# A change to a kernel

A Trainium2 kernel in Tile. Each change is traced through the code before it is run; then its result is given, and at the end why.

## The kernel

This version passes the check below.

~~~python
from contextlib import ExitStack
import concourse.bass as bass
import concourse.tile as tile
from concourse import mybir
from concourse.bass import ts
from concourse.masks import make_identity
from concourse._compat import with_exitstack
F32 = mybir.dt.float32
AF = mybir.ActivationFunctionType
ALU = mybir.AluOpType
AX = mybir.AxisListType
P = 128
EPS = 1e-5
NEG = -1e30
@with_exitstack
def kernel_body(ctx: ExitStack, tc: tile.TileContext, a: dict, out: bass.AP):
    nc = tc.nc
    x = a["x"]
    B, T, D = x.shape
    NT = B * T
    KC = D // P
    SUP = 512
    NS = NT // SUP
    Q = SUP // P
    GRP = 2048
    NG = NT // GRP
    GB = GRP // T
    SG = GRP // SUP
    H1 = a["W1T"].shape[1]
    HC = H1 // P
    NL = a["WihT"].shape[0]
    G4 = a["WihT"].shape[2]
    NM = G4 // P
    assert T == 64 and D == 256 and NT % GRP == 0
    def rows(t):
        return t.rearrange("b t d -> (b t) d").rearrange("(s q p) d -> s p q d", p=P, q=Q)
    x_r, out_r = rows(x), rows(out)
    const = ctx.enter_context(tc.tile_pool(name="const", bufs=1))
    psum = ctx.enter_context(tc.tile_pool(name="psum", bufs=8, space=bass.MemoryType.PSUM))
    dram = ctx.enter_context(tc.tile_pool(name="dram", bufs=1, space=bass.MemoryType.DRAM))
    hpool = ctx.enter_context(tc.tile_pool(name="hpool", bufs=1))
    def other_end(name, bufs):
        scope = ExitStack()
        return scope, scope.enter_context(tc.tile_pool(name=name, bufs=bufs, side="right"))
    last, hlast = other_end("hlast", 1)
    lstm_weights, lw = other_end("lw", 2)
    graph_weights, first = other_end("first", 1)
    def bank():
        return psum.tile([P, 512], F32, tag="ps", name="ps")
    def load_const(name, src, shape, pool=const):
        t = pool.tile(shape, F32, tag=name, name=name)
        nc.scalar.dma_start(t, src)
        return t
    def row_bcast(name, src, n, pool=const):
        t = pool.tile([P, n], F32, tag=name, name=name)
        nc.scalar.dma_start(t, bass.AP(tensor=src.tensor, offset=src.offset, ap=[[0, P], [1, n]]))
        return t
    def weight(name, src, pool=const):
        k, m = src.shape
        return load_const(name, src.rearrange("(c p) m -> p c m", p=P), [P, k // P, m], pool)
    ident = const.tile([P, P], F32, tag="ident", name="ident")
    make_identity(nc, ident)
    ones = const.tile([P, P], F32, tag="ones", name="ones")
    nc.gpsimd.memset(ones, 1.0)
    mhalf = const.tile([P, 8], F32, tag="mhalf", name="mhalf")
    nc.gpsimd.memset(mhalf, -0.5)
    def block_diag(name, src):
        t = const.tile([P, P], F32, tag=name, name=name)
        nc.vector.memset(t, 0.0)
        for r in range(0, P, T):
            nc.scalar.dma_start(t[r : r + T, r : r + T], src)
        return t
    adj_bd = block_diag("adj_bd", a["adj"])
    adjT_bd = block_diag("adjT_bd", a["adjT"])
    wg0 = weight("wg0", a["Wg0"], first)
    bg0 = row_bcast("bg0", a["bg0"], D, first)
    wg1 = weight("wg1", a["Wg1"], first)
    bg1 = load_const("bg1", a["bg1"], [P, KC], first)
    bih = load_const("bih", a["bih"], [P, NL, NM])
    bhh = load_const("bhh", a["bhh"], [P, NL, NM])
    w1 = weight("w1", a["W1T"])
    w2 = weight("w2", a["W2T"])
    bn1 = load_const("bn1", a["bn1"], [P, 3, HC])
    bn2 = load_const("bn2", a["bn2"], [P, 3, KC])
    wqk = const.tile([P, KC, D], F32, tag="wqk", name="wqk")
    wvo = const.tile([P, KC, D], F32, tag="wvo", name="wvo")
    lbias = const.tile([P, NL, NM], F32, tag="lbias", name="lbias")
    nc.vector.tensor_add(lbias, bih, bhh)
    rs_col = const.tile([P, 1], F32, tag="rs_col", name="rs_col")
    nc.vector.reduce_sum(rs_col, adj_bd, axis=AX.X)
    rsb = first.tile([P, D], F32, tag="rsb", name="rsb")
    nc.vector.tensor_scalar_mul(rsb, bg0, rs_col)
    rs_row = first.tile([P, P], F32, tag="rs_row", name="rs_row")
    ps = bank()
    nc.tensor.matmul(ps[:, :P], ones, adjT_bd, start=True, stop=True)
    nc.vector.tensor_copy(rs_row, ps[:, :P])
    ahT = const.tile([P, P], F32, tag="ahT", name="ahT")
    scr = first.tile([P, P], F32, tag="scr", name="scr")
    deg = const.tile([P, 4], F32, tag="deg", name="deg")
    nc.vector.tensor_add(scr, adj_bd, ident)
    nc.vector.reduce_sum(deg[:, 0:1], scr, axis=AX.X)
    nc.vector.tensor_mul(scr, scr, ident)
    nc.vector.reduce_sum(deg[:, 1:2], scr, axis=AX.X)
    nc.vector.tensor_add(ahT, adjT_bd, ident)
    nc.vector.reduce_sum(deg[:, 2:3], ahT, axis=AX.X)
    nc.vector.tensor_add(deg[:, 0:1], deg[:, 0:1], deg[:, 2:3])
    nc.vector.tensor_sub(deg[:, 0:1], deg[:, 0:1], deg[:, 1:2])
    nc.gpsimd.tensor_tensor(deg[:, 3:4], deg[:, 0:1], mhalf[:, 0:1], ALU.pow)
    dd = first.tile([P, P], F32, tag="dd", name="dd")
    nc.vector.tensor_scalar_mul(dd, ident, deg[:, 3:4])
    ps = bank()
    nc.tensor.matmul(ps[:, :P], ones, dd, start=True, stop=True)
    nc.vector.scalar_tensor_tensor(ahT, ahT, deg[:, 3:4], ps[:, :P], op0=ALU.mult, op1=ALU.mult)
    adj3 = const.tile([P, 3, P], F32, tag="adj3", name="adj3")
    nc.vector.tensor_mul(adj3[:, 0, :], adjT_bd, ident)
    nc.gpsimd.affine_select(adj3[:, 1, :], adjT_bd, pattern=[[-1, P]], base=0, channel_multiplier=1,
                            compare_op=ALU.is_gt, fill=0.0)
    nc.gpsimd.affine_select(adj3[:, 2, :], adjT_bd, pattern=[[1, P]], base=0, channel_multiplier=-1,
                            compare_op=ALU.is_gt, fill=0.0)
    smask = const.tile([P, P], F32, tag="smask", name="smask")
    nc.gpsimd.affine_select(smask, adj_bd, pattern=[[-1, P]], base=0, channel_multiplier=1,
                            compare_op=ALU.is_ge, fill=NEG)
    nc.vector.memset(smask[T:P, 0:T], NEG)
    def bcast_q(t):
        return t[:, None, :].to_broadcast([P, Q, t.shape[1]])
    def layernorm_relu(pool, src, tag="ln_h", bufs=None):
        st = pool.tile([P, Q, 6], F32, tag="ln_st", name="ln_st")
        mv = pool.tile([P, Q, 2], F32, tag="ln_mv", name="ln_mv")
        rn = pool.tile([P, 2, Q], F32, tag="ln_rn", name="ln_rn")
        h = pool.tile([P, Q, D], F32, tag=tag, name=tag, bufs=bufs)
        for q in range(Q):
            nc.vector.bn_stats(st[:, q, :], src[:, q, :])
            nc.vector.bn_aggr(mv[:, q, :], st[:, q, :])
        nc.vector.tensor_scalar_add(rn[:, 0, :], mv[:, :, 1], EPS)
        nc.gpsimd.tensor_tensor(rn[:, 0, :], rn[:, 0, :], mhalf[:, :Q], ALU.pow)
        nc.vector.scalar_tensor_tensor(rn[:, 1, :], mv[:, :, 0], -1.0, rn[:, 0, :],
                                       op0=ALU.mult, op1=ALU.mult)
        for q in range(Q):
            nc.scalar.activation(h[:, q, :], src[:, q, :], AF.Relu,
                                 bias=rn[:, 1, q : q + 1], scale=rn[:, 0, q : q + 1])
        return h
    def aggregate(pool, h, mT, tag):
        g = pool.tile([P, KC, SUP], F32, tag=tag, name=tag)
        for c in range(KC):
            p_ = bank()
            for q in range(Q):
                nc.tensor.matmul(p_[:, ts(q, P)], h[:, q, ts(c, P)], mT, start=True, stop=True)
            nc.vector.tensor_copy(g[:, c, :], p_)
        return g
    def to_token_major(src, add, dst):
        for q2 in range(0, Q, 2):
            p_ = bank().rearrange("p (q d) -> p q d", q=2)
            for q in range(2):
                for c in range(KC):
                    nc.tensor.transpose(p_[:, q, ts(c, P)], src(c, q2 + q), ident)
            nc.vector.tensor_add(dst[:, q2 : q2 + 2, :], add[:, q2 : q2 + 2, :], p_)
    hbuf = [(hpool if g < NG else hlast).tile([P, KC, GRP], F32, tag=f"hT{g}", name=f"hT{g}")
            for g in range(NG + 1)]
    hT = hbuf[1:]
    def place(s):
        return hbuf[s // SG], (s % SG) * SUP
    def graphs(s, c):
        v = hT[s // SG][:, c, :].rearrange("p (t b) -> p b t", b=GB)
        b = (s % SG) * (SUP // T)
        return v[:, b : b + SUP // T, :]
    def pipelined(gens, skew):
        gens, live, r = list(gens), [], 0
        with tc.manual_schedule():
            while gens or live:
                if gens and r % skew == 0:
                    live.insert(0, gens.pop(0))
                live = [g for g in live if next(g, "end") != "end"]
                r += 1
    with tc.tile_pool(name="pa", bufs=2) as pa, tc.tile_pool(name="pax", bufs=3) as pax:
        def graph_part(s):
            xt = pax.tile([P, Q, D], F32, tag="xt", name="xt")
            nc.sync.dma_start(xt, x_r[s])
            h = layernorm_relu(pa, xt)
            yield
            g0 = aggregate(pa, h, adjT_bd, "g0")
            yield
            h1 = pa.tile([P, Q, D], F32, tag="h1", name="h1")
            for q2 in range(0, Q, 2):
                p_ = bank().rearrange("p (q d) -> p q d", q=2)
                for q in range(2):
                    for c in range(KC):
                        nc.tensor.matmul(p_[:, q, :], g0[:, c, ts(q2 + q, P)], wg0[:, c, :],
                                         start=(c == 0), stop=(c == KC - 1))
                nc.vector.tensor_add(h1[:, q2 : q2 + 2, :], p_,
                                     rsb[:, None, :].to_broadcast([P, 2, D]))
            nc.scalar.activation(h1, h1, AF.Relu)
            yield
            g1 = aggregate(pa, h1, adjT_bd, "g1")
            yield
            for o in range(KC):
                p_ = bank()
                for c in range(KC):
                    nc.tensor.matmul(p_, wg1[:, c, ts(o, P)], g1[:, c, :],
                                     start=(c == 0), stop=(c == KC - 1))
                t = pa.tile([P, SUP], F32, tag="h2", name="h2")
                nc.vector.scalar_tensor_tensor(
                    t.rearrange("p (q n) -> p q n", q=Q), bcast_q(rs_row), bg1[:, o : o + 1],
                    p_.rearrange("p (q n) -> p q n", q=Q), op0=ALU.mult, op1=ALU.add)
                nc.scalar.activation(graphs(s, o), t.rearrange("p (b t) -> p b t", t=T), AF.Relu)
            yield
        pipelined(map(graph_part, range(NS)), 1)
    graph_weights.close()
    with tc.tile_pool(name="wt", bufs=1) as wt:
        wqkv = wt.tile([P, KC, 3 * D], F32, tag="wqkv", name="wqkv")
        nc.scalar.dma_start(wqkv, a["Wqkv"].rearrange("(c p) m -> p c m", p=P))
        wo = wt.tile([P, KC, D], F32, tag="wo", name="wo")
        nc.scalar.dma_start(wo, a["Wo"].rearrange("(c p) m -> p c m", p=P))
        wT = wt.tile([P, 3 * KC, D], F32, tag="wT", name="wT")
        for k in range(3):
            p_ = bank().rearrange("p (d c) -> p d c", d=KC)
            for d in range(KC):
                for c in range(KC):
                    nc.tensor.transpose(p_[:, d, ts(c, P)], wqkv[:, c, ts(k * KC + d, P)], ident)
            nc.vector.tensor_copy(wT[:, k * KC : (k + 1) * KC, :], p_)
        for left, right, to in ((0, wT[:, KC : 2 * KC, :], wqk), (2, wo, wvo)):
            p_ = bank().rearrange("p (c m) -> p c m", c=KC)
            for c in range(KC):
                for d in range(KC):
                    nc.tensor.matmul(p_[:, c, :], wT[:, left * KC + d, ts(c, P)], right[:, d, :],
                                     start=(d == 0), stop=(d == KC - 1))
            nc.vector.tensor_copy(to, p_)
    with tc.tile_pool(name="lg", bufs=2) as lg, \
            tc.tile_pool(name="lh", bufs=3) as lh:
        for p in range(1, NL + 1):
            l = p - 1
            wih = lw.tile([P, KC, G4], F32, tag="wih", name="wih")
            nc.sync.dma_start(wih, a["WihT"][l].rearrange("(c p) m -> p c m", p=P))
            whh = None
            if p > 1:
                whh = lw.tile([P, KC, G4], F32, tag="whh", name="whh")
                nc.sync.dma_start(whh, a["WhhT"][l].rearrange("(c p) m -> p c m", p=P))
            nw = T // p
            per = 512 // GB
            nblk = -(-nw // per)
            cut = [i * nw // nblk for i in range(nblk + 1)]
            blocks = [(g, w0, w1 - w0) for g in range(NG) for w0, w1 in zip(cut, cut[1:])]
            def cols(blk, c, j):
                g, w0, n = blk
                v = hT[g][:, c, :].rearrange("p (t b) -> p t b", b=GB)
                return v[:, w0 * p + j : (w0 + n - 1) * p + j + 1 : p, :]
            def step(blk, j, state):
                last = j == p - 1
                N = blk[2] * GB
                gate = {}
                for name, gi, fn in (("i", 0, AF.Sigmoid), ("g", 2, AF.Tanh),
                                     ("f", 1, AF.Sigmoid), ("o", 3, AF.Sigmoid)):
                    if name == "f" and j == 0:
                        continue
                    gt = lg.tile([P, KC, 512], F32, tag=f"g{name}", name=f"g{name}")
                    gate[name] = gt
                    for hc in range(KC):
                        m = gi * KC + hc
                        p_ = bank()
                        ops = [(wih, cols(blk, c, j), c) for c in range(KC)]
                        if j > 0:
                            ops += [(whh, state["h"][:, c, :N], c) for c in range(KC)]
                        for n, (w, r, c) in enumerate(ops):
                            o_ = p_[:, :N]
                            if n < KC:
                                o_ = o_.rearrange("p (w b) -> p w b", b=GB)
                            nc.tensor.matmul(o_, w[:, c, ts(m, P)], r,
                                             start=(n == 0), stop=(n == len(ops) - 1))
                        nc.scalar.activation(gt[:, hc, :N], p_[:, :N], fn,
                                             bias=lbias[:, l, m : m + 1])
                i_, g_, o_ = (gate[k][:, :, :N] for k in "igo")
                if j == 0:
                    cell = lg.tile([P, KC, 512], F32, tag="cell", name="cell")
                    state["c"] = cell
                    c_ = cell[:, :, :N]
                    nc.vector.tensor_mul(c_, i_, g_)
                else:
                    c_ = state["c"][:, :, :N]
                    nc.vector.tensor_mul(i_, i_, g_)
                    nc.vector.tensor_mul(c_, gate["f"][:, :, :N], c_)
                    nc.vector.tensor_add(c_, c_, i_)
                nc.scalar.activation(g_, c_, AF.Tanh)
                if not last:
                    hn = lh.tile([P, KC, 512], F32, tag="hn", name="hn")
                    nc.vector.tensor_mul(hn[:, :, :N], o_, g_)
                    state["h"] = hn
                else:
                    for c in range(KC):
                        nc.vector.tensor_mul(
                            cols(blk, c, j),
                            gate["o"][:, c, :N].rearrange("p (w b) -> p w b", b=GB),
                            gate["g"][:, c, :N].rearrange("p (w b) -> p w b", b=GB))
            for k in range(0, len(blocks), 2):
                pair = [(blk, {}) for blk in blocks[k : k + 2]]
                for j in range(p):
                    for blk, state in pair:
                        step(blk, j, state)
    lstm_weights.close()
    x1d = [dram.tile([P, Q, D], F32, tag=f"x1d{s}", name=f"x1d{s}") for s in range(NS)]
    def bn_coeffs(pool, stats, nch, prm, name):
        mv = pool.tile([P, nch, 2], F32, tag=f"{name}mv", name=f"{name}mv")
        co = const.tile([P, 3, nch], F32, tag=f"{name}co", name=f"{name}co")
        for c in range(nch):
            nc.vector.bn_aggr(mv[:, c, :], stats[:, c, :, :].rearrange("p s k -> p (s k)"))
        nc.vector.tensor_scalar_add(co[:, 2, :], mv[:, :, 1], EPS)
        nc.gpsimd.tensor_tensor(co[:, 2, :], co[:, 2, :], mhalf[:, :nch], ALU.pow)
        nc.vector.tensor_mul(co[:, 0, :], co[:, 2, :], prm[:, 1, :])
        nc.vector.tensor_mul(co[:, 1, :], mv[:, :, 0], co[:, 0, :])
        nc.vector.tensor_sub(co[:, 1, :], prm[:, 2, :], co[:, 1, :])
        return co
    with tc.tile_pool(name="pz", bufs=1) as pz:
        zb = [pz.tile([P, HC - KC, SUP], F32, tag=f"z{s}", name=f"z{s}") for s in range(NS)]
        st1 = pz.tile([P, HC, NS, 6], F32, tag="st1", name="st1")
        st2 = pz.tile([P, KC, NS, 6], F32, tag="st2", name="st2")
        def zslot(s, c):
            g, c0 = place(s)
            return g[:, c, c0 : c0 + SUP] if c < KC else zb[s][:, c - KC, :]
        def first_product(s, pb, pbx):
            xt = pbx.tile([P, Q, D], F32, tag="xt", name="xt")
            nc.sync.dma_start(xt, x_r[s])
            hs = pb.tile([P, KC, SUP], F32, tag="hs", name="hs")
            for c in range(KC):
                nc.gpsimd.tensor_copy(hs[:, c, :].rearrange("p (b t) -> p b t", t=T), graphs(s, c))
            x1 = pbx.tile([P, Q, D], F32, tag="x1", name="x1")
            yield
            to_token_major(lambda c, q: hs[:, c, ts(q, P)], xt, x1)
            nc.sync.dma_start(x1d[s], x1)
            h = layernorm_relu(pb, x1)
            yield
            ag = aggregate(pb, h, ahT, "ag")
            yield
            for o in range(HC):
                p_ = bank()
                for c in range(KC):
                    nc.tensor.matmul(p_, w1[:, c, ts(o, P)], ag[:, c, :],
                                     start=(c == 0), stop=(c == KC - 1))
                z = zslot(s, o)
                nc.scalar.activation(z, p_, AF.Identity, bias=bn1[:, 0, o : o + 1])
                nc.vector.bn_stats(st1[:, o, s, :], z)
            yield
        with tc.tile_pool(name="pb", bufs=2) as pb, tc.tile_pool(name="pbx", bufs=2) as pbx:
            pipelined((first_product(s, pb, pbx) for s in range(NS)), 1)
        last.close()
        late = ctx.enter_context(tc.tile_pool(name="late", bufs=1, side="right"))
        wl2 = [weight(f"wl2_{k}", a["W"][k], late) for k in range(3)]
        bl2 = row_bcast("bl2", a["bias"], D, late)
        co1 = bn_coeffs(pz, st1, HC, bn1, "bn1")
        def second_product(s):
            for c in range(HC):
                z = zslot(s, c)
                nc.scalar.activation(z, z, AF.Relu, bias=co1[:, 1, c : c + 1],
                                     scale=co1[:, 0, c : c + 1])
            yield
            acc = []
            for o in range(KC):
                p_ = bank()
                acc.append(p_)
                for c in range(HC):
                    nc.tensor.matmul(p_, w2[:, c, ts(o, P)], zslot(s, c),
                                     start=(c == 0), stop=(c == HC - 1))
            for o in range(KC):
                y = zslot(s, o)
                nc.vector.tensor_scalar_add(y, acc[o], bn2[:, 0, o : o + 1])
                nc.vector.bn_stats(st2[:, o, s, :], y)
            yield
        pipelined(map(second_product, range(NS)), 1)
        co2 = bn_coeffs(pz, st2, KC, bn2, "bn2")
    with tc.tile_pool(name="pc", bufs=2) as pc, tc.tile_pool(name="pc1", bufs=1) as pc1:
        def rest(s):
            g, c0 = place(s)
            x1 = pc.tile([P, Q, D], F32, tag="x1", name="x1")
            nc.sync.dma_start(x1, x1d[s])
            y = g[:, :, c0 : c0 + SUP]
            for c in range(KC):
                nc.vector.tensor_scalar(y[:, c, :], y[:, c, :], co2[:, 0, c : c + 1],
                                        co2[:, 1, c : c + 1], op0=ALU.mult, op1=ALU.add)
            yield
            x2 = pc.tile([P, Q, D], F32, tag="x2", name="x2")
            to_token_major(lambda c, q: y[:, c, ts(q, P)], x1, x2)
            h = layernorm_relu(pc, x2)
            nc.gpsimd.tensor_add(x2, x2, bcast_q(bl2))
            yield
            ag = pc1.tile([P, KC, 3, SUP], F32, tag="ag3", name="ag3")
            for c in range(KC):
                for q2 in range(0, Q, 2):
                    half = [bank()[:, : 6 * T].rearrange("p (q k n) -> p q k n", q=2, k=3)
                            for _ in range(2)]
                    for q in range(2):
                        for b in range(2):
                            r = slice(b * T, (b + 1) * T)
                            nc.tensor.matmul(half[b][:, q], h[r, q2 + q, ts(c, P)], adj3[r, :, r],
                                             start=True, stop=True)
                    for b in range(2):
                        copy = nc.vector.tensor_copy if b else nc.scalar.copy
                        to = ag[:, c, :, q2 * P : (q2 + 2) * P].rearrange("p k (q n) -> p q k n", q=2)
                        copy(to[:, :, :, b * T : (b + 1) * T], half[b])
            yield
            x3 = pc.tile([P, Q, D], F32, tag="x3", name="x3", bufs=4)
            for q2 in range(0, Q, 2):
                p_ = bank().rearrange("p (q d) -> p q d", q=2)
                for q in range(2):
                    for n in range(3 * KC):
                        c, k = divmod(n, 3)
                        nc.tensor.matmul(p_[:, q, :], ag[:, c, k, ts(q2 + q, P)], wl2[k][:, c, :],
                                         start=(n == 0), stop=(n == 3 * KC - 1))
                nc.vector.tensor_add(x3[:, q2 : q2 + 2, :], x2[:, q2 : q2 + 2, :], p_)
            h = layernorm_relu(pc, x3, "ln_h3", 4)
            yield
            h3T = pc.tile([P, KC, SUP], F32, tag="h3T", name="h3T")
            for c in range(KC):
                p_ = bank()
                for q in range(Q):
                    nc.tensor.transpose(p_[:, ts(q, P)], h[:, q, ts(c, P)], ident)
                nc.vector.tensor_copy(h3T[:, c, :], p_)
            yield
            qk = pc1.tile([P, KC, SUP], F32, tag="qk", name="qk")
            for o in range(KC):
                p_ = bank()
                for c in range(KC):
                    nc.tensor.matmul(p_, wqk[:, c, ts(o, P)], h3T[:, c, :],
                                     start=(c == 0), stop=(c == KC - 1))
                nc.scalar.copy(qk[:, o, :], p_)
            yield
            p_ = bank()
            for q in range(Q):
                for c in range(KC):
                    nc.tensor.matmul(p_[:, ts(q, P)], qk[:, c, ts(q, P)], h3T[:, c, ts(q, P)],
                                     start=(c == 0), stop=(c == KC - 1))
            sc = pc1.tile([P, Q, P], F32, tag="sc", name="sc")
            nc.vector.scalar_tensor_tensor(sc, p_.rearrange("p (q n) -> p q n", q=Q), D ** -0.5,
                                           bcast_q(smask), op0=ALU.mult, op1=ALU.add)
            mx = pc.tile([P, 3, Q], F32, tag="mx", name="mx", bufs=3)
            nc.vector.tensor_reduce(mx[:, 0, :], sc, AX.X, ALU.max, negate=True)
            for q in range(Q):
                nc.scalar.activation(sc[:, q, :], sc[:, q, :], AF.Exp, bias=mx[:, 0, q : q + 1],
                                     accum_out=mx[:, 1, q : q + 1])
            nc.vector.reciprocal(mx[:, 2, :], mx[:, 1, :])
            yield
            p_ = bank()
            for q in range(Q):
                nc.tensor.transpose(p_[:, ts(q, P)], sc[:, q, :], ident)
            eT = pc1.tile([P, SUP], F32, tag="eT", name="eT")
            nc.vector.tensor_copy(eT, p_)
            yield
            yT = pc1.tile([P, KC, SUP], F32, tag="yT", name="yT")
            for c in range(KC):
                p_ = bank()
                for q in range(Q):
                    nc.tensor.matmul(p_[:, ts(q, P)], h[:, q, ts(c, P)], eT[:, ts(q, P)],
                                     start=True, stop=True)
                nc.scalar.copy(yT[:, c, :], p_)
            yield
            for q2 in range(0, Q, 2):
                p_ = bank().rearrange("p (q d) -> p q d", q=2)
                for q in range(2):
                    for c in range(KC):
                        nc.tensor.matmul(p_[:, q, :], yT[:, c, ts(q2 + q, P)], wvo[:, c, :],
                                         start=(c == 0), stop=(c == KC - 1))
                for q in range(2):
                    nc.vector.scalar_tensor_tensor(x3[:, q2 + q, :], p_[:, q, :],
                                                   mx[:, 2, q2 + q : q2 + q + 1],
                                                   x3[:, q2 + q, :], op0=ALU.mult, op1=ALU.add)
            nc.sync.dma_start(out_r[s], x3)
            yield
        pipelined(map(rest, range(NS)), 2)
def kernel(x, adj, L0_gnn_Wg0, L0_gnn_bg0, L0_gnn_Wg1, L0_gnn_bg1, L0_gnn_Wih, L0_gnn_Whh,
           L0_gnn_bih, L0_gnn_bhh, L1_gnn_W1, L1_gnn_b1, L1_gnn_g1, L1_gnn_be1, L1_gnn_W2,
           L1_gnn_b2, L1_gnn_g2, L1_gnn_be2, L2_gnn_W, L2_gnn_bias, L3_gnn_Wqkv, L3_gnn_Wo):
    import numpy as np
    import concourse.bacc as bacc
    from concourse.bass_utils import run_bass_kernel_spmd as run
    def cols(v):
        v = np.asarray(v)
        v = v.reshape(*v.shape[:-1], -1, P)
        return np.moveaxis(v, -1, 0)
    laid = {
        "x": x, "adj": adj, "adjT": np.asarray(adj).T,
        "Wg0": L0_gnn_Wg0, "bg0": L0_gnn_bg0, "Wg1": L0_gnn_Wg1, "bg1": cols(L0_gnn_bg1),
        "WihT": np.asarray(L0_gnn_Wih).transpose(0, 2, 1),
        "WhhT": np.asarray(L0_gnn_Whh).transpose(0, 2, 1),
        "bih": cols(L0_gnn_bih), "bhh": cols(L0_gnn_bhh),
        "W1T": np.asarray(L1_gnn_W1).T, "W2T": np.asarray(L1_gnn_W2).T,
        "bn1": cols(np.stack([L1_gnn_b1, L1_gnn_g1, L1_gnn_be1])),
        "bn2": cols(np.stack([L1_gnn_b2, L1_gnn_g2, L1_gnn_be2])),
        "W": L2_gnn_W, "bias": L2_gnn_bias, "Wqkv": L3_gnn_Wqkv, "Wo": L3_gnn_Wo,
    }
    nc = bacc.Bacc("TRN2", target_bir_lowering=False, num_devices=1)
    arrays, aps = {}, {}
    for name, v in laid.items():
        v = np.ascontiguousarray(v)
        arrays[f"in_{name}_dram"] = v
        aps[name] = nc.dram_tensor(f"in_{name}_dram", v.shape, mybir.dt.from_np(v.dtype),
                                   kind="ExternalInput").ap()
    out = nc.dram_tensor("out_dram", x.shape, F32, kind="ExternalOutput").ap()
    with tile.TileContext(nc) as tc:
        kernel_body(tc, aps, out)
    r = run(nc, [arrays], core_ids=[0])
    return r.results[0]["out_dram"]
~~~

## The check

Each version is built for the chip and then run in the instruction-level simulator with its race detector on. The run must end, and the outputs must be finite and agree with the reference within bounds. A version can fail by a data race, a semaphore race, a deadlock, NaN or inf, wrong values, a read of memory that it has not written, or a refusal by the build. The simulator fills memory that was never written with NaN and refuses most reads of bytes that still belong to an earlier tile. Tile gives a tile its slot at its first write; tiles of one tag take their slots in the order in which the code first writes them, while other ready work may be reordered; a deadlock over slots is found when the kernel is built. The race detector takes semaphore waits and drains, with what follows from them, as order. Queue order serves between TensorE's matmuls and transposes, except in the row-tile case below; on another engine it does not order a compute instruction's write after an earlier compute instruction's read, whatever the distance. It also counts as data races, when nothing orders them, two engines on one PSUM bank and 32-partition quadrant, reads included; two matmuls from different row tiles of one tiling mode into one bank and quadrant; and two Pool instructions in which different Q7 cores both read or both write the same 16 partitions, the cores being counted from each operand's start partition. A wait on an engine's compute instruction covers its earlier compute instructions. Most reads of SBUF or PSUM bytes last written under another tensor's name are refused, padding included.

## Change 1, to the kernel above

~~~diff
--- before.py
+++ after.py
@@ -60,12 +60,12 @@
         return load_const(name, src.rearrange("(c p) m -> p c m", p=P), [P, k // P, m], pool)
     ident = const.tile([P, P], F32, tag="ident", name="ident")
     make_identity(nc, ident)
-    ones = const.tile([P, P], F32, tag="ones", name="ones")
+    ones = first.tile([P, P], F32, tag="ones", name="ones")
     nc.gpsimd.memset(ones, 1.0)
     mhalf = const.tile([P, 8], F32, tag="mhalf", name="mhalf")
     nc.gpsimd.memset(mhalf, -0.5)
     def block_diag(name, src):
-        t = const.tile([P, P], F32, tag=name, name=name)
+        t = first.tile([P, P], F32, tag=name, name=name)
         nc.vector.memset(t, 0.0)
         for r in range(0, P, T):
             nc.scalar.dma_start(t[r : r + T, r : r + T], src)
@@ -78,12 +78,8 @@
     bg1 = load_const("bg1", a["bg1"], [P, KC], first)
     bih = load_const("bih", a["bih"], [P, NL, NM])
     bhh = load_const("bhh", a["bhh"], [P, NL, NM])
-    w1 = weight("w1", a["W1T"])
-    w2 = weight("w2", a["W2T"])
     bn1 = load_const("bn1", a["bn1"], [P, 3, HC])
     bn2 = load_const("bn2", a["bn2"], [P, 3, KC])
-    wqk = const.tile([P, KC, D], F32, tag="wqk", name="wqk")
-    wvo = const.tile([P, KC, D], F32, tag="wvo", name="wvo")
     lbias = const.tile([P, NL, NM], F32, tag="lbias", name="lbias")
     nc.vector.tensor_add(lbias, bih, bhh)
     rs_col = const.tile([P, 1], F32, tag="rs_col", name="rs_col")
@@ -154,9 +150,8 @@
                 for c in range(KC):
                     nc.tensor.transpose(p_[:, q, ts(c, P)], src(c, q2 + q), ident)
             nc.vector.tensor_add(dst[:, q2 : q2 + 2, :], add[:, q2 : q2 + 2, :], p_)
-    hbuf = [(hpool if g < NG else hlast).tile([P, KC, GRP], F32, tag=f"hT{g}", name=f"hT{g}")
-            for g in range(NG + 1)]
-    hT = hbuf[1:]
+    hT = [(hpool if g < NG - 1 else hlast).tile([P, KC, GRP], F32, tag=f"hT{g}", name=f"hT{g}")
+          for g in range(NG)]
     def place(s):
         return hbuf[s // SG], (s % SG) * SUP
     def graphs(s, c):
@@ -171,11 +166,32 @@
                     live.insert(0, gens.pop(0))
                 live = [g for g in live if next(g, "end") != "end"]
                 r += 1
+    A11, A12, A21, A22, S1, S2, S4 = range(7)
+    S3 = A21
+    OF = (None, A11, A12, S4, A22, S1, S2, S3)
+    def load_lstm(src, tag):
+        w = lw.tile([P, 7, 4, P], F32, tag=tag, name=tag, bufs=2 if tag == "wih" else 1)
+        v = src.rearrange("(c p) (g h m) -> h c p g m", p=P, g=4, m=P)
+        for h in range(2):
+            for c in range(2):
+                nc.sync.dma_start(w[:, 2 * h + c], v[h, c])
+        return w
+    def weight_sums(w):
+        g = nc.gpsimd
+        g.tensor_add(w[:, S1], w[:, A21], w[:, A22])
+        g.tensor_sub(w[:, S2], w[:, S1], w[:, A11])
+        g.tensor_sub(w[:, S3], w[:, A11], w[:, A21])
+        g.tensor_sub(w[:, S4], w[:, A12], w[:, S2])
+    GATES = (("i", 0, AF.Sigmoid), ("g", 2, AF.Tanh), ("f", 1, AF.Sigmoid), ("o", 3, AF.Sigmoid))
     with tc.tile_pool(name="pa", bufs=2) as pa, tc.tile_pool(name="pax", bufs=3) as pax:
         def graph_part(s):
             xt = pax.tile([P, Q, D], F32, tag="xt", name="xt")
+            if s == 5:
+                wih0.append(load_lstm(a["WihT"][0], "wih"))
             nc.sync.dma_start(xt, x_r[s])
             h = layernorm_relu(pa, xt)
+            if s == 9:
+                weight_sums(wih0[0])
             yield
             g0 = aggregate(pa, h, adjT_bd, "g0")
             yield
@@ -203,97 +219,175 @@
                     p_.rearrange("p (q n) -> p q n", q=Q), op0=ALU.mult, op1=ALU.add)
                 nc.scalar.activation(graphs(s, o), t.rearrange("p (b t) -> p b t", t=T), AF.Relu)
             yield
+        wih0 = []
         pipelined(map(graph_part, range(NS)), 1)
     graph_weights.close()
-    with tc.tile_pool(name="wt", bufs=1) as wt:
-        wqkv = wt.tile([P, KC, 3 * D], F32, tag="wqkv", name="wqkv")
-        nc.scalar.dma_start(wqkv, a["Wqkv"].rearrange("(c p) m -> p c m", p=P))
-        wo = wt.tile([P, KC, D], F32, tag="wo", name="wo")
-        nc.scalar.dma_start(wo, a["Wo"].rearrange("(c p) m -> p c m", p=P))
-        wT = wt.tile([P, 3 * KC, D], F32, tag="wT", name="wT")
-        for k in range(3):
-            p_ = bank().rearrange("p (d c) -> p d c", d=KC)
-            for d in range(KC):
-                for c in range(KC):
-                    nc.tensor.transpose(p_[:, d, ts(c, P)], wqkv[:, c, ts(k * KC + d, P)], ident)
-            nc.vector.tensor_copy(wT[:, k * KC : (k + 1) * KC, :], p_)
-        for left, right, to in ((0, wT[:, KC : 2 * KC, :], wqk), (2, wo, wvo)):
-            p_ = bank().rearrange("p (c m) -> p c m", c=KC)
-            for c in range(KC):
-                for d in range(KC):
-                    nc.tensor.matmul(p_[:, c, :], wT[:, left * KC + d, ts(c, P)], right[:, d, :],
-                                     start=(d == 0), stop=(d == KC - 1))
-            nc.vector.tensor_copy(to, p_)
-    with tc.tile_pool(name="lg", bufs=2) as lg, \
-            tc.tile_pool(name="lh", bufs=3) as lh:
-        for p in range(1, NL + 1):
-            l = p - 1
-            wih = lw.tile([P, KC, G4], F32, tag="wih", name="wih")
-            nc.sync.dma_start(wih, a["WihT"][l].rearrange("(c p) m -> p c m", p=P))
-            whh = None
-            if p > 1:
-                whh = lw.tile([P, KC, G4], F32, tag="whh", name="whh")
-                nc.sync.dma_start(whh, a["WhhT"][l].rearrange("(c p) m -> p c m", p=P))
+    with tc.tile_pool(name="lg", bufs=1) as lg, tc.tile_pool(name="lh", bufs=2) as lh:
+        events = []
+        def at(t, fn, *args):
+            events.append((t, len(events), fn, args))
+        def wide(v):
+            return v.rearrange("p (w b) -> p w b", b=GB)
+        def cols(blk, c, p, j):
+            g, w0, n = blk
+            v = hT[g][:, c, :].rearrange("p (t b) -> p t b", b=GB)
+            return v[:, w0 * p + j : (w0 + n - 1) * p + j + 1 : p, :]
+        def pairs_of(p):
             nw = T // p
             per = 512 // GB
             nblk = -(-nw // per)
             cut = [i * nw // nblk for i in range(nblk + 1)]
-            blocks = [(g, w0, w1 - w0) for g in range(NG) for w0, w1 in zip(cut, cut[1:])]
-            def cols(blk, c, j):
-                g, w0, n = blk
-                v = hT[g][:, c, :].rearrange("p (t b) -> p t b", b=GB)
-                return v[:, w0 * p + j : (w0 + n - 1) * p + j + 1 : p, :]
-            def step(blk, j, state):
-                last = j == p - 1
-                N = blk[2] * GB
-                gate = {}
-                for name, gi, fn in (("i", 0, AF.Sigmoid), ("g", 2, AF.Tanh),
-                                     ("f", 1, AF.Sigmoid), ("o", 3, AF.Sigmoid)):
-                    if name == "f" and j == 0:
-                        continue
-                    gt = lg.tile([P, KC, 512], F32, tag=f"g{name}", name=f"g{name}")
-                    gate[name] = gt
-                    for hc in range(KC):
-                        m = gi * KC + hc
-                        p_ = bank()
-                        ops = [(wih, cols(blk, c, j), c) for c in range(KC)]
-                        if j > 0:
-                            ops += [(whh, state["h"][:, c, :N], c) for c in range(KC)]
-                        for n, (w, r, c) in enumerate(ops):
-                            o_ = p_[:, :N]
-                            if n < KC:
-                                o_ = o_.rearrange("p (w b) -> p w b", b=GB)
-                            nc.tensor.matmul(o_, w[:, c, ts(m, P)], r,
-                                             start=(n == 0), stop=(n == len(ops) - 1))
-                        nc.scalar.activation(gt[:, hc, :N], p_[:, :N], fn,
-                                             bias=lbias[:, l, m : m + 1])
-                i_, g_, o_ = (gate[k][:, :, :N] for k in "igo")
-                if j == 0:
-                    cell = lg.tile([P, KC, 512], F32, tag="cell", name="cell")
-                    state["c"] = cell
-                    c_ = cell[:, :, :N]
-                    nc.vector.tensor_mul(c_, i_, g_)
-                else:
-                    c_ = state["c"][:, :, :N]
-                    nc.vector.tensor_mul(i_, i_, g_)
-                    nc.vector.tensor_mul(c_, gate["f"][:, :, :N], c_)
-                    nc.vector.tensor_add(c_, c_, i_)
-                nc.scalar.activation(g_, c_, AF.Tanh)
-                if not last:
-                    hn = lh.tile([P, KC, 512], F32, tag="hn", name="hn")
-                    nc.vector.tensor_mul(hn[:, :, :N], o_, g_)
-                    state["h"] = hn
-                else:
-                    for c in range(KC):
-                        nc.vector.tensor_mul(
-                            cols(blk, c, j),
-                            gate["o"][:, c, :N].rearrange("p (w b) -> p w b", b=GB),
-                            gate["g"][:, c, :N].rearrange("p (w b) -> p w b", b=GB))
-            for k in range(0, len(blocks), 2):
-                pair = [(blk, {}) for blk in blocks[k : k + 2]]
+            parts = [(w0, w1 - w0) for w0, w1 in zip(cut, cut[1:])]
+            if nblk % 2 == 0 and nw % nblk == 0:
+                return [[(g, *w) for w in parts[k : k + 2]] for g in range(NG)
+                        for k in range(0, nblk, 2)]
+            return [[(g + d, *w) for d in range(2)] for g in range(0, NG, 2) for w in parts]
+        def input_sums(st, j):
+            t = st["tx"] = lh.tile([P, 4, 512], F32, tag="tx", name="tx")
+            b = [[cols(blk, c, st["p"], j) for c in range(KC)] for blk in st["blk"]]
+            t1, t2, t3, t4 = (wide(t[:, k, : st["N"]]) for k in range(4))
+            yield nc.vector.tensor_sub(t1, b[1][0], b[0][0])
+            yield nc.vector.tensor_sub(t2, b[1][1], t1)
+            yield nc.vector.tensor_sub(t3, b[1][1], b[1][0])
+            yield nc.vector.tensor_sub(t4, b[0][1], t2)
+        def state(st, n, h_of_o, last, j):
+            o, tanh_c = h_of_o
+            if last:
+                for c in range(KC):
+                    nc.vector.tensor_mul(cols(st["blk"][n], c, st["p"], j),
+                                         wide(o[:, n, c, : st["N"]]), wide(tanh_c[:, n, c, : st["N"]]))
+                return
+            if n == 0:
+                st["h"] = lh.tile([P, 2, KC, 512], F32, tag="h", name="h")
+            nc.vector.tensor_mul(st["h"][:, n, :, : st["N"]], o[:, n, :, : st["N"]],
+                                 tanh_c[:, n, :, : st["N"]])
+        def state_sums(st):
+            N = st["N"]
+            t = st["th"] = lh.tile([P, 3, 512], F32, tag="th", name="th")
+            h = st["h"][:, :, :, :N]
+            yield nc.vector.tensor_sub(t[:, 0, :N], h[:, 1, 0], h[:, 0, 0])
+            yield nc.vector.tensor_sub(t[:, 1, :N], h[:, 1, 1], t[:, 0, :N])
+            yield nc.vector.tensor_sub(h[:, 1, 0], h[:, 1, 1], h[:, 1, 0])
+            yield nc.vector.tensor_sub(t[:, 2, :N], h[:, 0, 1], t[:, 1, :N])
+        def gate(t0, u, st, j, l, w, gi, fn):
+            N = st["N"]
+            blk, r = st["blk"], {}
+            wih, whh = w
+            def product(bank_, k):
+                if bank_ not in r:
+                    r[bank_] = bank()
+                first_ = (bank_, k) in (("a", 1), ("b", 5), ("c", 2))
+                p_, tx = r[bank_], st["tx"]
+                x_ = (cols(blk[0], 0, st["p"], j), cols(blk[0], 1, st["p"], j),
+                      cols(blk[1], 1, st["p"], j), *(wide(tx[:, i, :N]) for i in (3, 0, 1, 2)))[k - 1]
+                nc.tensor.matmul(wide(p_[:, :N]), wih[0][:, OF[k], gi, :], x_,
+                                 start=first_, stop=(j == 0), skip_group_check=True)
+                if j:
+                    h, th = st["h"], st["th"]
+                    h_ = (h[:, 0, 0, :N], h[:, 0, 1, :N], h[:, 1, 1, :N], th[:, 2, :N], th[:, 0, :N],
+                          th[:, 1, :N], h[:, 1, 0, :N])[k - 1]
+                    nc.tensor.matmul(p_[:, :N], whh[0][:, OF[k], gi, :], h_,
+                                     start=False, stop=True, skip_group_check=True)
+            def slot(n, hc):
+                return r["G"][:, n, hc, :N]
+            def new():
+                r["G"] = lg.tile([P, 2, KC, 512], F32, tag="gate", name="gate", bufs=4)
+            def act(n, hc, bank_=None):
+                m = gi * KC + hc
+                to = r["G"][:, :, hc, :N] if n is None else slot(n, hc)
+                nc.scalar.activation(to, r[bank_][:, :N] if bank_ else to, fn,
+                                     bias=lbias[:, l, m : m + 1])
+            def add(n, hc, bank_):
+                nc.vector.tensor_add(slot(n, hc), slot(n, hc), r[bank_][:, :N])
+            def copy(op, n, hc, bank_):
+                op(slot(n, hc), r[bank_][:, :N])
+            at(t0 - 0.01, new)
+            for k, (bank_, pr) in {0: ("c", 2), 1: ("a", 1), 3: ("b", 5), 4: ("a", 6), 9: ("a", 7),
+                                   12: ("a", 4), 13: ("b", 3)}.items():
+                at(t0 + k, product, bank_, pr)
+            at(t0 + 1, copy, nc.scalar.copy, 0, 0, "c")
+            at(t0 + 2, add, 0, 0, "a")
+            at(t0 + 4, copy, nc.vector.tensor_copy, 1, 1, "b")
+            at(t0 + 5, copy, nc.scalar.copy, 1, 0, "a")
+            at(t0 + 10, add, 1, 1, "a")
+            at(t0 + 10 + 0.8 * u, act, 1, 1)
+            at(t0 + 13, act, 0, 1, "a")
+            at(t0 + 14, add, 1, 0, "b")
+            at(t0 + 14 + 0.8 * u, act, None, 0)
+            return r, t0 + 14 + 2 * u
+        def both(fn, st, *tiles):
+            def one(n):
+                fn(*((t["G"] if isinstance(t, dict) and "G" in t else st["c"])[:, n, :, : st["N"]]
+                     for t in tiles))
+            return one
+        def tanh_of(o_, c):
+            nc.scalar.activation(o_, c, AF.Tanh)
+        def step(t0, st, j, last, l, w):
+            p = st["p"]
+            u = 1 / 1.72 if j else 1 / 0.86
+            sums = input_sums(st, j)
+            for k in range(4):
+                at(t0 - 5 * u + k * u, next, sums)
+            g, end, t = {}, {}, t0
+            for name, gi, fn in GATES:
+                if j or name != "f":
+                    g[name], end[name] = gate(t, u, st, j, l, w, gi, fn)
+                    t += 7
+            if j == 0:
+                def new_cell():
+                    st["c"] = lh.tile([P, 2, KC, 512], F32, tag="cell", name="cell")
+                at(end["g"] - 0.01, new_cell)
+                e = end["g"]
+                for n, engine in enumerate((nc.gpsimd, nc.vector)):
+                    at(e, both(engine.tensor_mul, st, "c", g["i"], g["g"]), n)
+                squash, g["t"] = both(tanh_of, st, g["g"], "c"), g["g"]
+                ready = (e + 4.0 * u, e + 5.5 * u)
+            else:
+                mul = both(nc.gpsimd.tensor_mul, st, g["g"], g["i"], g["g"])
+                keep = both(nc.gpsimd.tensor_mul, st, "c", g["f"], "c")
+                plus = both(nc.gpsimd.tensor_add, st, "c", "c", g["g"])
+                e = end["f"]
+                for n in range(2):
+                    at(end["g"] + 0.1 * n, mul, n)
+                    at(e + 0.2 * n, keep, n)
+                    at(e + 0.2 * n + 0.1, plus, n)
+                squash, g["t"] = both(tanh_of, st, g["f"], "c"), g["f"]
+                ready = (e + 6.0 * u, e + 11.0 * u)
+            for n in range(2):
+                at(ready[n], squash, n)
+                h_at = max(ready[n] + 1.5 * u, end["o"] + 1.5 * n * u)
+                at(h_at, lambda n=n: state(st, n, (g["o"]["G"], g["t"]["G"]), last, j))
+            if not last:
+                sums = state_sums(st)
+                for k in range(4):
+                    at(h_at + (1.5 + k) * u, next, sums)
+            return t
+        wt = {l: ([], []) for l in range(NL)}
+        def load(l, which):
+            src, tag = (a["WihT"], "wih") if which == 0 else (a["WhhT"], "whh")
+            wt[l][which].append(load_lstm(src[l], tag))
+        t = 0.0
+        wt[0][0].append(wih0[0])
+        for p in range(1, NL + 1):
+            l = p - 1
+            if p < NL:
+                at(t + 7.5, load, l + 1, 0)
+                at(t + 40, lambda l=l: weight_sums(wt[l + 1][0][0]))
+            if p > 1:
+                at(t + 7.5, load, l, 1)
+            whh_due = p > 1
+            pairs = pairs_of(p)
+            for k in range(0, len(pairs), 2):
+                sts = [{"blk": blk, "N": blk[0][2] * GB, "p": p} for blk in pairs[k : k + 2]]
                 for j in range(p):
-                    for blk, state in pair:
-                        step(blk, j, state)
+                    for st in sts:
+                        if j and whh_due:
+                            whh_due = False
+                            at(t - 6, lambda l=l: weight_sums(wt[l][1][0]))
+                        t = step(t, st, j, j == p - 1, l, wt[l])
+        with tc.manual_schedule():
+            for _, _, fn, args in sorted(events, key=lambda e: e[:2]):
+                fn(*args)
     lstm_weights.close()
     x1d = [dram.tile([P, Q, D], F32, tag=f"x1d{s}", name=f"x1d{s}") for s in range(NS)]
     def bn_coeffs(pool, stats, nch, prm, name):
@@ -307,7 +401,11 @@
         nc.vector.tensor_mul(co[:, 1, :], mv[:, :, 0], co[:, 0, :])
         nc.vector.tensor_sub(co[:, 1, :], prm[:, 2, :], co[:, 1, :])
         return co
+    spare = ctx.enter_context(tc.tile_pool(name="spare", bufs=1))
+    hbuf = [spare.tile([P, KC, GRP], F32, tag="hS", name="hS"), *hT]
     with tc.tile_pool(name="pz", bufs=1) as pz:
+        w1 = weight("w1", a["W1T"], pz)
+        w2 = weight("w2", a["W2T"], pz)
         zb = [pz.tile([P, HC - KC, SUP], F32, tag=f"z{s}", name=f"z{s}") for s in range(NS)]
         st1 = pz.tile([P, HC, NS, 6], F32, tag="st1", name="st1")
         st2 = pz.tile([P, KC, NS, 6], F32, tag="st2", name="st2")
@@ -343,6 +441,12 @@
         late = ctx.enter_context(tc.tile_pool(name="late", bufs=1, side="right"))
         wl2 = [weight(f"wl2_{k}", a["W"][k], late) for k in range(3)]
         bl2 = row_bcast("bl2", a["bias"], D, late)
+        wqk = late.tile([P, KC, D], F32, tag="wqk", name="wqk")
+        wvo = late.tile([P, KC, D], F32, tag="wvo", name="wvo")
+        products = ExitStack()
+        wt = products.enter_context(tc.tile_pool(name="wt", bufs=1))
+        wqkv = weight("wqkv", a["Wqkv"], wt)
+        wo = weight("wo", a["Wo"], wt)
         co1 = bn_coeffs(pz, st1, HC, bn1, "bn1")
         def second_product(s):
             for c in range(HC):
@@ -364,6 +468,22 @@
             yield
         pipelined(map(second_product, range(NS)), 1)
         co2 = bn_coeffs(pz, st2, KC, bn2, "bn2")
+        with tc.manual_schedule():
+            wT = wt.tile([P, 3 * KC, D], F32, tag="wT", name="wT")
+            for k in range(3):
+                p_ = bank().rearrange("p (d c) -> p d c", d=KC)
+                for d in range(KC):
+                    for c in range(KC):
+                        nc.tensor.transpose(p_[:, d, ts(c, P)], wqkv[:, c, ts(k * KC + d, P)], ident)
+                nc.scalar.copy(wT[:, k * KC : (k + 1) * KC, :], p_)
+            for left, right, to in ((0, wT[:, KC : 2 * KC, :], wqk), (2, wo, wvo)):
+                p_ = bank().rearrange("p (c m) -> p c m", c=KC)
+                for c in range(KC):
+                    for d in range(KC):
+                        nc.tensor.matmul(p_[:, c, :], wT[:, left * KC + d, ts(c, P)],
+                                         right[:, d, :], start=(d == 0), stop=(d == KC - 1))
+                nc.scalar.copy(to, p_)
+        products.close()
     with tc.tile_pool(name="pc", bufs=2) as pc, tc.tile_pool(name="pc1", bufs=1) as pc1:
         def rest(s):
             g, c0 = place(s)
~~~

### Trace

1. Hunks, in order.
 - `ones`, `adj_bd`, `adjT_bd` move from `const` to `first`.
 - `w1`, `w2`, `wqk`, `wvo` leave `const`.
 - `hT` becomes NG tiles, the last in `hlast`; `hbuf` is defined later.
 - New `load_lstm` and `weight_sums`: tags `wih` (2 slots) and `whh` (1 slot), shape [P,7,4,P].
 - `graph_part` loads layer 0 weights at s==5 and sums them at s==9.
 - The LSTM is rewritten as timed events: tags `gate` (4), `tx`, `h`, `th`, `cell` (2 each), three banks per gate.
 - `spare` holds `hS`; `w1`, `w2` go to `pz`; `wqk`, `wvo` go to `late`; the weight products run from `wt` after the second product.

2. Sizes. Not all of the dimensions are printed. A layout that fits has NT=8192: NG=4, NS=16, GB=32, KC=2, with NL=4 and H1=512. With NG=8, nine 16 KiB tiles plus `zb` would already overflow the passing code. The rest is counted with these values.

3. Does anything read the `first` tiles after `graph_weights.close()`? `adjT_bd` is used by `aggregate` in `graph_part` and in setup; later aggregates use `ahT` and `adj3`, both in `const`. `ones` serves two setup matmuls. Nothing later names them.

4. Is the product algebra right? `v[h, c]` goes to slot 2h+c, so slots 0..3 are A11, A12, A21, A22 (output half, input chunk). The sums are S1=A21+A22, S2=S1-A11, S3=A11-A21 in place of A21, S4=A12-S2. A21 is read by S1 before S3 overwrites it, and Tile tracks that write-after-read. Inputs: T1=B12-B11, T2=B22-T1, T3=B22-B12, T4=B21-T2. `OF` and `x_` pair M1=A11·B11, M2=A12·B21, M3=S4·B22, M4=A22·T4, M5=S1·T1, M6=S2·T2, M7=S3·T3. `h_` uses the same order, with `h[:, 1, 0]` overwritten by T3 after its last use as B12.

5. Gate events.
 - Slot(0,0) = bank c (M2) + bank a (M1): C11.
 - At +4 bank a gains M6, and slot(1,0) copies it at +5.
 - At +9 bank a gains M7; slot(1,1) = M5+M1+M6+M7: C22.
 - At +12 bank a gains M4, giving C21, activated at +13.
 - Bank b is M5+M3 at +13; slot(1,0) gains it: C12.
 Each matches the Winograd form with T4 negated. At equal times the product is appended before the copy or act, so +4 and +13 are ordered correctly.

6. Do the accumulations after a mid-group read hold? `first_` is true only for (a,1), (b,5), (c,2), each the first matmul in its own bank. The Trainium skill says a matmul without `first_mm` adds where the bit is set, that VectorE and ScalarE leave the bits alone, and that a synchronised mid-group read is allowed. No second group opens in the bank, so the sum survives.

7. PSUM slots. Gates start 7 apart and span 14, with c dead after +1. The ninth bank in sequence is written at least 18 units after the first, whose last use is at +14 or earlier. There are eight slots, so no cycle.

8. `gate` slots, four. For j>0 (u=0.58), starts are 0,7,14,21. i dies at 22.26, g at 29.46, f and o at 37.03. The next step first writes at 29,36,43,50, so at 36 the live tiles are f, o, next i, next g: four exactly.
 For j=0 (u=1.16), i dies at 23.33 and g,o at 32.07; the next writes fall at 22 and 29. At 22 i,g,o and the new i are live: four. At 29 i is gone: four.
 From the last j>0 step (t=28) to a new j=0 step (t=56): the write at 57 finds g,f,o plus itself; at 64 g is gone (57.46). From j=0 at 21 to j=1 at 42: the write at 43 finds i,g,o; at 50 i is gone (44.33). No write needs a fifth slot.

9. The other rings. For j>0 `tx` lives from -2.9 to 33, and its third user starts at 53. `h` from a step at 0 is written at 36.16 and read until 90; the same pair's next one starts at 92.16, with the other pair holding the second slot. After j=0 it lives 30.33 to 76, with the next at 78.16. `th` is similar. `cell` is last read at 35.55 in the last step, and a new one comes after 79. The dictionary entries `st["tx"]` and `st["h"]` are replaced only after the last product that looks them up.

10. Can the early `input_sums` read columns before the previous layer writes them? Layer p ends with groups 2,3 (p=1: group 3), and the next layer begins with groups 0,1. The tight case is p=3 to p=4: groups 2,3 are written by 9.03 after the new start, and the second step's sums begin at 21-5.8=15.2. Order holds. Within one step, column writes at 36.16 follow the last direct read at 34. For p=3 the cuts are 0,10,21; pairing across groups keeps N equal at 320 or 352.

11. Weights. Layer 0 is loaded at s=5, summed at s=9, before the LSTM. In each layer the next `wih` load at t+7.5 follows the old slot's last product at t+6. `whh` has one slot: its load at t+7.5 also follows t+6, and its sums at t-6 (36 for p=2) precede j=1 at 42. `wt` is rebound later, after all these callbacks have run.

12. Legality. GpSimd events touch only SBUF tiles; `add` has one PSUM input; output and rhs views agree as [P,w,b]. Reads stop at `:N`, which was written under the same tile.

13. Space in the LSTM: hpool 49152, hlast 16384, lw 43008, lg 32768, lh 16384+16384+12288+16384=61440: 202752. `const` adds about 3.6 KB, near 206400 against about 212,800. The `pz` phase: const 3600, hT 49152, hS and hlast 32768, pz 76096, pb and pbx about 41300, near 202900. Both fit.

14. `hbuf`: `[hS, *hT]` keeps the shift by one; z for group g lands in the tile before the one `graphs` reads. After `last.close()` only `hS` and hT0..hT2 are used, none in `hlast`. `wt` opens above `pz` after `pb` closes and is closed before `pz`; `wqk`, `wvo` are written before `rest`.

15. Weighing. No fault was found. The riskiest access is the fourth `gate` slot, closed by `at(end["g"] + 0.1 * n, mul, n)` freeing i before the next step's first copy. `skip_group_check` is an unseen builder argument, so some doubt remains, as over the assumed sizes. The forecast is a pass.

Verdict before the run: it passes the check (chance of passing: 83 in 100).

### Result

The version passed the check. It also gave the right result on a Trainium2 chip.

## Why change 1 passed

A near version deadlocked:

~~~text
DeadlockException: Deadlock detected!
Tile wih_2760 (needed by I-2761, InstDMACopy from kernel.py::177) is waiting for a slot of tag 'wih' (without tag= or offset=, a tile's tag is its name) of pool 'lw' (bufs=2); all of that tag's slots are held by wih_1351, wih_1934.
Tile gate_2398 (needed by I-2407, InstTensorCopy from kernel.py::303) is waiting for a slot of tag 'gate' (without tag= or offset=, a tile's tag is its name) of pool 'lg' (bufs=4); all of that tag's slots are held by gate_2291, gate_2318, gate_2352, gate_2374.
If the tiles on a line above must be live at the same time, raise bufs= for their tag or give some of them another tag.
[cut]
~~~

From that version to this one (the hunks that bear on the fault; 3 others are left out):

~~~diff
--- before.py
+++ after.py
@@ -305,15 +305,15 @@
             for k, (bank_, pr) in {0: ("c", 2), 1: ("a", 1), 3: ("b", 5), 4: ("a", 6), 9: ("a", 7),
                                    12: ("a", 4), 13: ("b", 3)}.items():
-                at(t0 + k * d, product, bank_, pr)
-            at(t0 + 1 * d, copy, nc.scalar.copy, 0, 0, "c")
-            at(t0 + 2 * d, add, 0, 0, "a")
-            at(t0 + 4 * d, copy, nc.vector.tensor_copy, 1, 1, "b")
-            at(t0 + 5 * d, copy, nc.scalar.copy, 1, 0, "a")
-            at(t0 + 10 * d, add, 1, 1, "a")
-            at(t0 + 10 * d + 0.8, act, 1, 1)
-            at(t0 + 13 * d, act, 0, 1, "a")
-            at(t0 + 14 * d, add, 1, 0, "b")
-            at(t0 + 14 * d + 0.8, act, None, 0)
-            return r, t0 + 14 * d + 2.0
+                at(t0 + k, product, bank_, pr)
+            at(t0 + 1, copy, nc.scalar.copy, 0, 0, "c")
+            at(t0 + 2, add, 0, 0, "a")
+            at(t0 + 4, copy, nc.vector.tensor_copy, 1, 1, "b")
+            at(t0 + 5, copy, nc.scalar.copy, 1, 0, "a")
+            at(t0 + 10, add, 1, 1, "a")
+            at(t0 + 10 + 0.8 * u, act, 1, 1)
+            at(t0 + 13, act, 0, 1, "a")
+            at(t0 + 14, add, 1, 0, "b")
+            at(t0 + 14 + 0.8 * u, act, None, 0)
+            return r, t0 + 14 + 2 * u
         def both(fn, st, *tiles):
             def one(n):
@@ -325,13 +325,13 @@
         def step(t0, st, j, last, l, w):
             p = st["p"]
-            d = max(st["N"] / 512 * 0.86, 0.2) * (2 if j else 1)
+            u = 1 / 1.72 if j else 1 / 0.86
             sums = input_sums(st, j)
             for k in range(4):
-                at(t0 - 5 + k, next, sums)
+                at(t0 - 5 * u + k * u, next, sums)
             g, end, t = {}, {}, t0
             for name, gi, fn in GATES:
                 if j or name != "f":
-                    g[name], end[name] = gate(t, d, st, j, l, w, gi, fn)
-                    t += 7 * d
+                    g[name], end[name] = gate(t, u, st, j, l, w, gi, fn)
+                    t += 7
             if j == 0:
                 def new_cell():
@@ -353,13 +353,13 @@
                     at(e + 0.2 * n + 0.1, plus, n)
                 squash, g["t"] = both(tanh_of, st, g["f"], "c"), g["f"]
-                ready = (e + 6.0, e + 11.0)
+                ready = (e + 6.0 * u, e + 11.0 * u)
             for n in range(2):
                 at(ready[n], squash, n)
-                h_at = max(ready[n] + 1.5, end["o"] + 1.5 * n)
+                h_at = max(ready[n] + 1.5 * u, end["o"] + 1.5 * n * u)
                 at(h_at, lambda n=n: state(st, n, (g["o"]["G"], g["t"]["G"]), last, j))
             if not last:
                 sums = state_sums(st)
                 for k in range(4):
-                    at(h_at + 1.5 + k, next, sums)
+                    at(h_at + (1.5 + k) * u, next, sums)
             return t
         wt = {l: ([], []) for l in range(NL)}
~~~

The place that tells the two versions apart is the four-slot tag `gate` where a step with `j > 0` is followed by one with `j == 0`. `state` holds the old f and o tiles until `h_at`. With full blocks (N = 512, which `GRP = 2048` and `T == 64` give for p = 1, 2 and 4), one event unit is one product in every step. The old step's `h_at` comes 37.03 units after its start, from `end["o"] + 1.5 * n * u` with `u = 1 / 1.72`. The next step starts at 28 and first writes i, g and o at 29, 36 and 43, so f and o are free before the third write.

The near version counted time in units of `d` with fixed tails: 1.72 per product for `j > 0`, 0.86 for `j == 0`. The old f and o then lived to 35 × 1.72 + 2 + 1.5 = 63.7. The next step started at 48.16 and first wrote its gates at 49.02, 55.04 and 61.06. At 61.06 f, o and the new i and g filled all four slots, and the event that frees f and o stood later in the manual order.

The message shows `gate_2398` waiting on exactly four tiles. Likely they are those four; tile numbers after `wih_1934` suggest the second layer. The `wih_2760` line is likely a consequence: its tile comes later, and the stalled layer holds an older slot. The message does not name the roles.

The trace in hindsight. The forecast was right. Step 8 decided it: its lifetimes 37.03, 32.07, 29.46 and 22.26 recount, and no write needs a fifth slot. It does not write out the third `j == 0` write at 71, where the near version stuck; f and o are gone at 65.03. Step 15 names the release of i, while the near version failed over f and o.

Step 7 is false in "at least 18 units after the first": with c, a, b at 0, 1, 3 and gates 7 apart, the ninth bank is written at 17. The first, c, is last read at 1, so its conclusion stands.

Step 2 rested on assumed sizes. The result settles the build's acceptance of the space and of `skip_group_check`; the separate chip run gave right values.

To carry over. When a hand-ordered event list shares a small tag ring between steps of different pace, count the live tiles at every first write across each change of pace, with tails and starts in one unit.
